# A change to a kernel

A Trainium2 kernel in raw Bass. Each change is traced through the code before it is run; then its result is given, and at the end why.

## The inputs

From the reference program:

~~~python
kernel_name = 'mk_cond_seq_d4_seqx_r4_bf9d7d'
~~~

The reference program's inputs, by name, type and shape:

~~~text
x: float32 [4, 512, 288]
cond_1152: float32 [4, 288]
L0_cond_w_adaln: float32 [288, 1728]
L0_cond_b_adaln: float32 [1728]
L0_cond_w_qkv: float32 [288, 864]
L0_cond_b_qkv: float32 [864]
L0_cond_w_proj: float32 [288, 288]
L0_cond_b_proj: float32 [288]
L0_cond_w_gate: float32 [288, 4]
L0_cond_w1: float32 [4, 288, 1152]
L0_cond_b1: float32 [4, 1152]
L0_cond_w2: float32 [4, 1152, 288]
L0_cond_b2: float32 [4, 288]
L1_cond_qkv_w: float32 [288, 864]
L1_cond_qkv_b: float32 [864]
L1_cond_out_w: float32 [288, 288]
L1_cond_out_b: float32 [288]
L1_cond_w1: float32 [288, 1152]
L1_cond_b1: float32 [1152]
L1_cond_w2: float32 [1152, 288]
L1_cond_b2: float32 [288]
L1_cond_ada_w: float32 [288, 1728]
L1_cond_ada_b: float32 [1728]
L2_cond_W_qkv: float32 [288, 864]
L2_cond_b_qkv: float32 [864]
L2_cond_W_proj: float32 [288, 288]
L2_cond_b_proj: float32 [288]
L2_cond_W_fc1: float32 [288, 1152]
L2_cond_b_fc1: float32 [1152]
L2_cond_W_fc2: float32 [1152, 288]
L2_cond_b_fc2: float32 [288]
L2_cond_W_ada: float32 [288, 1728]
L2_cond_b_ada: float32 [1728]
L3_cond_P: float32 [288, 64]
L3_cond_W: float32 [2016, 288]
L3_cond_b: float32 [2016]
~~~

## The kernel

This version passes the check below. Parts that the changes do not touch are left out, as marked.

~~~python
import concourse.bass as bass
from concourse import mybir
from contextlib import ExitStack
F32 = mybir.dt.float32
F32R = mybir.dt.float32r
BF16 = mybir.dt.bfloat16
I32 = mybir.dt.int32
ALU = mybir.AluOpType
ACT = mybir.ActivationFunctionType
AX = mybir.AxisListType
ADD = bass.bass_isa.ReduceOp.add
B, N, C = 4, 512, 288
TOK = B * N
HEADS, HD = 16, 18
HID = 4 * C
EXPERTS = 4
LAYERS = 3
P = 128
TT = N // P
NT = TOK // P
KC = C // P
TAIL = C - KC * P
# ... lines 23 to 31 stand in the diff
UNITS = B * HM
LN_EPS = 1e-6
SCALE = float(HD) ** -0.5
D3 = 64
# ... lines 36 to 43 left out
CHUNK_BANK = (2, 3, 2)
QK_BANK = (0, 1, 7)
V_SET, EXPM_SET, U_SET = 1, 2, 5
EXPM_UNIT, U_UNIT = 15, UNITS - HM
PARTS = 5
# ... lines 49 to 54 left out
def build(nc, x, cond, layers, l3_P, l3_W, l3_b, out):
    ctx = ExitStack()
    with ctx:
        BASE = (nc.sbuf_base + 31) // 32 * 32
        top = [BASE]
        def at(name, shape, dt, offset):
            return nc.alloc_sbuf_tensor_at(name, shape, dt, offset=offset)
        def new(name, shape, dt):
            size = 2 if dt == BF16 else 4
            for n in shape[1:]:
                size *= n
            t = at(name, shape, dt, top[0])
            top[0] += (size + 31) // 32 * 32
            return t
# ... lines 69 to 71 left out
        XR = new("residual", [P, NT, C], F32)
        xo = region(2 * KC * TOK * 4)
        XS = at("x_split", [P, B, 2, KC, N], F32R, xo)
        OT = at("o_t", [P, B * HG, N], F32, xo)
        XT = new("x_tail", [TB, TOK], F32R)
        ra = region(32768)
        Q6 = at("q_stack", [STK + 1, HG, 4, N], BF16, ra)
        K6 = at("k_stack", [STK + 1, HG, 4, N], BF16, ra + 16384)
        XN = [at("x_norm0", [P, TT, XNW], F32, ra), at("x_norm1", [P, TT, XNW], F32, ra + 9728)]
        OH_ = at("o_hi", [P, KC, N], F32R, ra + 5632)
# ... lines 82 to 88 stand in the diff
        L3J = at("l3_junk", [VP, C], F32, ra + 23040)
        UT0 = ra
        ID8 = at("ident8", [D3, 8, D3], F32, UT0)
        AS = at("skew_pm", [D3, 2, B, D3], F32, UT0 + 2048)
        NRM = at("skew_norm", [D3, 16], F32, UT0 + 4096)
        NBC = at("norm_rows", [B, 4 + D3], F32, UT0 + 4160)
# ... lines 95 to 97 left out
        NW = at("wy", [D3, 8, D3], F32, UT0)
        QV = at("qr_v", [96, 3, D3], F32, UT0 + 2048)
        ET = at("e_t", [D3, C], F32, UT0 + 3200)
        GG = at("u_rot", [P, KC + 1, B * D3], F32, UT0 + 4352)
        rb = region(59392)
        PE_ = at("probs", [P, TT, 4, N], F32, rb)
        VST = at("v_stage", [P, HG, TT, 4, 32], F32, rb + 32768)
        V = at("v", [P, NT, C], F32, rb + 40960)
# ... lines 106 to 112 stand in the diff
        W2H = at("w2_hi", [P, HM, C], F32R, rb + 23040)
        W2L = at("w2_lo", [P, HM, C], F32R, rb + 33408)
        TA = at("attn_branch", [P, 2, C], F32, rb + 56064)
# ... lines 116 to 127 left out
        WPT = new("wproj_tail", [TB, C], F32R)
        GMSA = new("gate_msa", [P, B, C], F32)
# ... lines 130 to 137 stand in the diff
        RSH = new("minus_half_var", [P, TT], F32)
# ... lines 139 to 143 left out
        SC = new("silu_c", [97, 3, B], F32)
        SCT = new("silu_tmp", [96, 2, 3 * B], F32)
        IDN = new("ident", [P, P], F32)
# ... lines 147 to 156 left out
        QX = new("qr_rows", [D3, 2, C], F32)
        PRAW = at("p_raw", [96, 3, D3], F32, top[0])
# ... lines 159 to 162 left out
        UO = new("skew_upper", [D3, B, D3], F32)
        RR = new("rot", [D3, 2, B, D3], F32)
# ... lines 165 to 167 left out
        UTT = new("u_t", [D3, C], F32)
        ZT = at("z_t", [D3, N], F32, ra + 22528)
        assert top[0] <= nc.sbuf_usable_end, (top[0], nc.sbuf_usable_end)
# ... lines 171 to 179 stand in the diff
            return ctx.enter_context(nc.semaphore(name))
        s_x = [sem(f"x_loaded{b}") for b in range(B)]
        s_in = sem("cond_loaded")
        s_ra = sem("raw_a_loaded")
        s_rb = sem("raw_b_loaded")
        s_wg = sem("wgate_loaded")
        s_cst = sem("constants_made")
# ... lines 187 to 192 stand in the diff
        s_gm = sem("gate_msa_loaded")
        s_gl = sem("gate_mlp_loaded")
        s_mc_ = sem("mod_cols_made")
        s_wsp = sem("weight_hi_made")
        s_wl = sem("weight_lo_made")
        s_dv = sem("vector_steps")
        s_xn = sem("x_normalised")
        s_tr = sem("x_transposed")
        s_fx = sem("x_modulated")
        s_hi = sem("x_hi_made")
        s_lo = sem("x_lo_made")
        s_qk = sem("qk_products")
        s_p1 = sem("qk_part0")
        s_r1 = sem("qk_rest")
        s_p2 = sem("qk_part1")
        s_p3 = sem("qk_part2")
        s_pd = [sem(f"qk_parts_stored{i}") for i in range(PARTS)]
        s_vm = sem("v_products")
        s_v = sem("v_copied")
        s_one = sem("ones_stored")
        s_or = sem("ones_row_loaded")
        s_ld = [sem(f"stacks_loaded{g}") for g in range(HG)]
        s_s = sem("scores_for_max")
        s_mx = sem("row_max_made")
# ... lines 217 to 248 left out
        s_pq = sem("p_turned")
        s_pt = sem("p_rows_copied")
# ... lines 251 to 260 left out
        s_out = sem("stored")
# ... lines 262 to 267 stand in the diff
            late = {1: 0, 2: 1}
# ... lines 269 to 303 left out
        split_no = {k: i for i, k in enumerate(events)}
# ... lines 305 to 322 left out
        RA, RB = loads(order_a), loads(order_b)
        def split_terms(H, L, T, XHi, XLo, XTa, wc, xc, tail):
            terms = []
            for c in range(KC):
                terms += [(H[:, c, wc], XHi[:, c, xc]), (L[:, c, wc], XHi[:, c, xc]), (H[:, c, wc], XLo[:, c, xc])]
# ... lines 328 to 335 stand in the diff
            if i == 2:
                return cols
# ... lines 338 to 342 left out
        def _(sp):
# ... lines 344 to 361 left out
            def load_w1(f):
                w1, b1, _, _ = ffn_weights(f)
                load_k288(RAW1, w1, b1, s_ra)
            def load_w2(f):
                _, _, w2, b2 = ffn_weights(f)
# ... lines 367 to 377 stand in the diff
            load_ada(0, 0)
            for b in range(B):
                sp.dma_start(XR[:, TT * b:TT * b + TT, :], x_v[b]).then_inc(s_x[b], 16)
                if b == 1:
                    sp.wait_ge(s_ra, RA["a", 0])
# ... lines 383 to 393 left out
            with nc.allow_non_contiguous_dma("columns of the condition"):
                for k in range(3):
                    sp.dma_start(SCD[:, 96 * k:96 * k + 96].rearrange("b p -> p b"), SC[0:96, k, :]).then_inc(s_scd, 16)
            for l in range(LAYERS):
                if l + 1 < LAYERS:
                    sp.wait_ge(s_wl, split_no["q", l, 3 * (KC + 1) - 1] + 1)
                    load_ada(l + 1, 0)
# ... lines 401 to 429 stand in the diff
                        store_gates(0)
                def place_max(bb, g):
                    sp.wait_ge(s_mc, 16 * l + 4 * bb + g + 1)
# ... lines 433 to 445 stand in the diff
                        store_gates(l + 1)
                        sp.wait_ge(s_mod, l + 2)
                    else:
                        sp.wait_ge(s_wl, split_no["p", l] + 1)
# ... lines 450 to 461 stand in the diff
                            beside()
                attention_loads(0, False, ffn_loads)
# ... lines 464 to 469 stand in the diff
                    if not last:
# ... lines 471 to 473 left out
                    sp.wait_ge(s_wl, split_done("2", f, HM - 1))
# ... lines 475 to 509 left out
        def _(gp):
# ... lines 511 to 566 left out
            def scale_rows():
# ... lines 568 to 580 left out
                gp.tensor_tensor(QX[:, 0, :], QX[:, 0, :], rd.to_broadcast([D3, C]), ALU.mult).then_inc(s_u, 1)
            gp.wait_ge(s_pt, 1)
            for k in range(D3):
                reflector(k)
# ... lines 585 to 598 stand in the diff
                    for raw, H in QKV_CHUNKS:
                        act.activation(qkv_cols(H, w, True), qkv_cols(raw, w, False), ACT.Copy).then_inc(s_wsp, 1)
# ... lines 601 to 622 left out
            def turned(l, s, b, chunks=range(KC + 1)):
                n = tn(l, s, b)
                for c in chunks:
                    rows = P if c < KC else T3
                    act.wait_ge(s_tr, 3 * n + c + 1)
                    if n >= 1:
                        act.wait_ge(s_lo, n)
                    src = psum[0:rows, CHUNK_BANK[c], :]
                    if s == 1:
# ... lines 632 to 638 stand in the diff
                            act.wait_ge(s_pj, NT * l + TT * b)
                        dst = OH_[:, c, :] if c < KC else OX[0:T3, :]
                    else:
                        dst = XS[:, b, 0, c, :] if c < KC else XT[0:T3, N * b:N * b + N]
# ... lines 643 to 662 stand in the diff
                    i = NT * l + TT * b + t
                    act.wait_ge(s_vm, i + 1)
                    act.activation(V[:, TT * b + t, :], psum[:, 5 + i % 2, 0:C], ACT.Copy).then_inc(s_v, 1)
            def o_t(l, i):
                act.wait_ge(s_av, 64 * l + 4 * i + 4)
                act.activation(OT[:, bass.ds(i, 1), :].rearrange("p o n -> p (o n)"), bk(6), ACT.Copy).then_inc(s_ot, 1)
            def attention(l, bb, g, first=False):
                i = 4 * bb + g
                for v in range(16):
# ... lines 672 to 680 stand in the diff
            act.activation(SCT[:, 0, :], SC[0:96, :, :].rearrange("p k b -> p (k b)"), ACT.Exp, scale=-1.0).then_inc(s_sce, 1)
            for l in range(LAYERS):
                if l == 0:
                    split_hi_qkv(l)
# ... lines 685 to 694 stand in the diff
                    act.activation(WGH[:, :, :], WGR[:, 0:KC, :], ACT.Copy)
                    act.activation(WGT[:, :], WGR[0:T3, KC, :], ACT.Copy).then_inc(s_ce, 1)
                    split_hi("p", l, RAWP, WPH, WPT, s_rb, RB["p", l])
                else:
                    split_hi_qkv(l)
                    qk_parts(l, 0)
                    qk_parts(l, 1)
                    turned(l, 0, 3)
# ... lines 703 to 709 stand in the diff
                        attention(l, bb, g)
                for g in range(1, HG):
                    attention(l, B - 1, g)
                f0, J = first_set(l), steps_of(l)
                act.wait_ge(s_ra, RA["1", f0])
# ... lines 715 to 717 left out
                for j in range(FIRST, J):
# ... lines 719 to 737 left out
                    if l == 0 and 0 <= j < UNITS and j % HM == 7:
                        act.wait_ge(s_cw, j // HM + 1)
                        tiles = slice(TT * (j // HM), TT * (j // HM + 1))
                        act.activation(CW[:, tiles, :], LG[:, tiles, :], ACT.Exp).then_inc(s_ce, 1)
                    if l + 1 < LAYERS and j == J - UNITS + P_UNIT:
                        split_hi("p", l + 1, RAWP, WPH, WPT, s_rb, RB["p", l + 1])
# ... lines 744 to 749 stand in the diff
            def last_x(b):
                for c in range(KC + 1):
                    rows = P if c < KC else TAIL
# ... lines 753 to 765 left out
        def _(pe):
            def products(dst, terms, stop=True):
                for n, (a, r) in enumerate(terms):
                    i = pe.matmul(dst, a, r, start=(n == 0), stop=(n == len(terms) - 1))
                return i
            MOD_PRODUCTS = 4 * (KC + 1) + 2
# ... lines 772 to 804 stand in the diff
                    rows = P if c < KC else T3
# ... lines 806 to 811 left out
                    if c == 2:
                        pe.wait_ge(s_fx, 3 * n + 1)
# ... lines 814 to 835 stand in the diff
                        pe.wait_ge(s_v, i - 1)
# ... lines 837 to 848 stand in the diff
                if not isinstance(need, int) or need > 0:
                    pe.wait_ge(s_mx, need)
                for j in range(2):
                    qt = 2 * (u % 2) + j
                    mm = pe.matmul(psum[:, 2 * (u % 2) + j, :], Q6[0:STK, g, u // 2, P * qt:P * qt + P], K6[0:STK, g, u // 2, :], start=True, stop=True)
# ... lines 854 to 859 stand in the diff
                    before = {0: -4, 1: -1, 2: -2, 15: 13}.get(v, v - 3)
                    pe.wait_ge(s_e, 256 * l + 16 * i + before + 1)
                kt, h = v // 4, v % 4
                pe.matmul(psum[:, score_bank(v), :], K6[0:STK + 1, g % 4, h, P * kt:P * kt + P], Q6[0:STK + 1, g % 4, h, :], start=True, stop=True).then_inc(s_st, 1)
            def use_probs(l, bb, g, kt, first):
# ... lines 865 to 870 left out
                for h in range(4):
                    mm = pe.matmul(psum[32 * h:32 * h + 32, 6, :], VST[:, g % 4, kt, h, :], PE_[:, kt, h, :],
                                   start=(kt == 0), stop=(kt == TT - 1))
                mm.then_inc(s_av, 1)
            def attention(l, bb, g, first=False, last=False):
                for u in range(8):
                    scores_t(l, bb, g, 2 * u, first)
# ... lines 878 to 885 stand in the diff
                        use_probs(l, bb, g - 1, 2 + u // 2, first)
                    if last and (g, u) in TAIL_STEPS:
# ... lines 888 to 979 left out
            def u_step(n):
# ... lines 981 to 1003 left out
                else:
                    for c in range(KC + 1):
                        rows = P if c < KC else TAIL
                        dst = psum[0:rows, 3, B * D3 * c:B * D3 * (c + 1)] if c < KC else psum[0:rows, 2, 0:B * D3]
                        mm = pe.matmul(dst, UTT[:, P * c:P * c + rows], RR[:, 0, :, :].rearrange("p b d -> p (b d)"), start=True, stop=True)
                mm.then_inc(s_pp, 1)
# ... lines 1010 to 1016 stand in the diff
# ... lines 1017 to 1019 left out
                for c in range(KC + 1):
                    rows = P if c < KC else TAIL
# ... lines 1022 to 1026 left out
            def change_last(b):
                pe.wait_ge(s_zc, b + 1)
                for t in range(TT):
                    if b == 0:
                        pe.wait_ge(s_ev, NT * len(SETS))
                    else:
                        pe.wait_ge(s_fin, TT * (b - 1) + t + 1)
                    pe.matmul(psum[:, 4 + t, 0:C], ZT[:, P * t:P * t + P], UTT[:, :], start=True, stop=True).then_inc(s_zo, 1)
# ... lines 1035 to 1050 stand in the diff
                    qkv(l, 0)
# ... lines 1052 to 1069 stand in the diff
                        attention(l, bb, g)
                for g in range(1, HG):
# ... lines 1072 to 1109 left out
        def _(dve):
            steps = [0]
            def link(i):
# ... lines 1113 to 1129 stand in the diff
                    if n < KC:
                        L, rows = WQL[:, n, :], slice(0, P)
                    else:
                        L, rows = WQT[:, :], slice(2 * TAIL, T3 + 1)
# ... lines 1134 to 1174 left out
            def low(l, s, b):
# ... lines 1176 to 1183 left out
                else:
                    H, L, T, cols = XS[:, b, 0], XS[:, b, 1], XT, slice(N * b, N * b + N)
                dve.tensor_tensor(L, FX[:, 0:KC, :], H.bitcast(F32), ALU.subtract)
                dve.wait_ge(s_hi, 3 * n + 3)
# ... lines 1188 to 1211 stand in the diff
                dve.wait_ge(s_mx, 128 * l + 8 * (i + 1))
                dve.transpose(MXT[:, g % 2, :], MX[:, g % 2, :]).then_inc(s_mc, 1)
                src = V[:, bass.ds(TT * bb, TT), 4 * HD * g:4 * HD * (g + 1)].rearrange("p t (h d) -> p t h d", d=HD)
                dst = VST[:, g, :, :, 0:HD]
                dve.tensor_copy(dst, src).then_inc(s_vs, 1)
# ... lines 1217 to 1444 left out
            first_stats(0)
# ... lines 1446 to 1466 stand in the diff
                    dve.wait_ge(s_ce, 1)
                    dve.tensor_tensor(WGL[:, :, :], WGR[:, 0:KC, :], WGH[:, :, :].bitcast(F32), ALU.subtract)
                    dve.tensor_tensor(WGT[2 * TAIL:T3, :], WGR[2 * TAIL:T3, KC, :], WGT[2 * TAIL:T3, :].bitcast(F32), ALU.subtract).then_inc(s_wl2, 1)
                    split_lo(("p", l), RAWP, WPH, WPL, WPT)
                    qkv(l, 2)
                else:
# ... lines 1473 to 1476 left out
                    qkv(l, 0, lambda: stats(B - 1, l, 0))
                    qkv(l, 1, lambda: normalise(l, 0, B - 1))
# ... lines 1479 to 1493 stand in the diff
                f0, J = first_set(l), steps_of(l)
                for j in range(FIRST, J):
# ... lines 1496 to 1512 left out
                    if j == W1_UNIT:
# ... lines 1514 to 1519 stand in the diff
                        gate_weights(j // HM)
                    if l + 1 < LAYERS and j == J - UNITS + P_UNIT:
# ... lines 1522 to 1567 left out
~~~

## The check

Each version is built for the chip and then run in the instruction-level simulator with its race detector on. The run must end, and the outputs must be finite and agree with the reference within bounds. A version can fail by a data race, a semaphore race, a deadlock, NaN or inf, wrong values, a read of memory that it has not written, or a refusal by the build. The simulator fills memory that was never written with NaN and refuses most reads of bytes that still belong to an earlier tile.

## Change 1, to the kernel above

~~~diff
--- before.py
+++ after.py
@@ -23,9 +23,11 @@
 T3 = 3 * TAIL
 TB = T3 + 2
 HG = HEADS // 4
-QM = C // 96
+QKC = 2 * C
+QN = (QKC + P - 1) // P
 HM = HID // P
 STK = 6 * HD
+MODW = 3 * C // 2
 PART_RUNS = [(0, 0, 3), (3, 1, 2), (5, 2, 1)]
 XNW = KC * P + T3
 SETS = [(0, e) for e in range(EXPERTS)] + [(1, 0), (2, 0)]
@@ -82,7 +84,7 @@
         FX = at("x_mod", [P, KC + 1, N], F32, ra + 16384)
         OL = at("o_lo", [P, KC, N], F32R, ra + 22528)
         OX = at("o_tail", [TB, N], F32R, ra + 26624)
-        QR = at("qk_r", [96, 3, N], F32, ra + 22528)
+        QR = at("qk_r", [P, 2, N], F32, ra + 28672)
         HF = at("hid_f", [P, 2, N], F32, ra + 28672)
         L3W = at("l3_w", [VP, VT_, C], F32, ra)
         SCB = at("silu_c_all", [P, B, C], F32, ra + 18432)
@@ -106,7 +108,7 @@
         WQH = at("wqkv_hi", [P, KC, 3 * C], F32R, rb)
         WQL = at("wqkv_lo", [P, KC, 3 * C], F32R, rb + 6912)
         WQT = at("wqkv_tail", [TB, 3 * C], F32R, rb + 13824)
-        PT = at("qk_parts", [96, PARTS, 3, N], BF16, rb + 17408)
+        PT = at("qk_parts", [P, PARTS, 3, N], BF16, rb + 17408)
         W1H = at("w1_hi", [P, KC, HID], F32R, rb)
         W1L = at("w1_lo", [P, KC, HID], F32R, rb + 9216)
         W1T = at("w1_tail", [TB, HID], F32R, rb + 18432)
@@ -130,8 +132,8 @@
         GMLP = new("gate_mlp", [P, B, C], F32)
         B2B = new("b2_rows", [P, 2, C], F32)
         T1 = new("branch", [P, TT, C], F32)
-        GROW = at("gate_rows", [B, 2, C], F32, top[0] - TT * C * 4)
-        MODC = new("mod_cols", [P, LAYERS, 4, KC + 1, B], F32)
+        GROW = at("mod_rows", [B, 6, C], F32, top[0] - TT * C * 4 - 2 * C * 4)
+        MODC = new("mod_cols", [P, LAYERS, KC + 1, 4, B], F32)
         MV = new("ln_stats", [P, NT, 2], F32)
         BN6 = new("bn6", [P, TT, 6], F32)
         RST = new("rstd", [P, NT], F32)
@@ -171,9 +173,9 @@
         psum = ctx.enter_context(nc.psum_tensor("psum", [P, 8, 512], F32))
         def bk(i):
             return psum[:, i, :]
-        QKD = [nc.dram_tensor(f"qk_parts_d{l}", [2, 3, B, C, N], BF16, kind="Internal").ap() for l in range(LAYERS)]
+        QKD = [nc.dram_tensor(f"qk_parts_d{l}", [3, B, QKC, N], BF16, kind="Internal").ap() for l in range(LAYERS)]
         ONED = nc.dram_tensor("ones_d", [HG, 16, P], BF16, kind="Internal").ap()
-        GD = [nc.dram_tensor(f"gates_d{l}", [2, B, C], F32, kind="Internal").ap() for l in range(LAYERS)]
+        GD = [nc.dram_tensor(f"mods_d{l}", [6, B, C], F32, kind="Internal").ap() for l in range(LAYERS)]
         VD = nc.dram_tensor("skew_d", [B, SKEW], F32, kind="Internal").ap()
         SCD = nc.dram_tensor("silu_d", [B, C], F32, kind="Internal").ap()
         def sem(name):
@@ -187,6 +189,8 @@
         s_sce = sem("exp_of_minus_c")
         s_sc = sem("silu_made")
         s_m0 = sem("first_mod_products")
+        s_mp = sem("mod_row_products")
+        s_ml = sem("mod_cols_loaded")
         s_mod = sem("mod_products")
         s_gr = sem("gate_rows_copied")
         s_gd = sem("gate_rows_stored")
@@ -262,6 +266,14 @@
         LOAD = 16 * 2 * len(PART_RUNS)
         def tn(l, s, b):
             return 12 * l + (b if s == 0 else 3 + s + 2 * b)
+        def qk_bank(b, m):
+            return QK_BANK[(QN * b + m) % 3]
+        def chunk(m):
+            return min(P, QKC - P * m)
+        def parts_in(l, b, k):
+            return (QN * (B * l + b + 1) - k + PARTS - 1) // PARTS
+        def rows_copied(l):
+            return 2 + 4 * l
         def add_unit(u):
             return 6 if u < UNITS - HM else 2
         def steps_beside(j):
@@ -328,8 +340,8 @@
             return terms + [(T[0:tail, wc], XTa[0:tail, xc])]
         def ada(l):
             return [ADA0, ADA[1]] if l == 0 else ADA
-        def gate_rows(l, g):
-            return (slice(0, B), 4 if l == 0 else 7 - g, slice(192 * g, 192 * g + C))
+        def gate_rows(g):
+            return (slice(0, B), 4, slice(192 * g, 192 * g + C))
         QKV_CHUNKS = [(RAWQ[:, c, :], WQH[:, c, :]) for c in range(KC)] + [(RAWQ[0:TB, KC, :], WQT[:, :])]
         def qkv_cols(w, i, by_channel):
             cols = w[:, C * i:C * (i + 1)]
@@ -367,11 +379,22 @@
                 sp.dma_start(RAW2, w2.rearrange("(k p) n -> p k n", p=P)).then_inc(s_rb, 16)
                 sp.dma_start(B2B[:, f % 2, :], b2.partition_broadcast(P)).then_inc(s_b2[f % 2], 16)
             def store_gates(l):
-                sp.wait_ge(s_gr, 2 * (l + 1))
-                sp.dma_start(GD[l].rearrange("g b c -> b g c"), GROW[:, :, :]).then_inc(s_gd, 16)
+                sp.wait_ge(s_gr, rows_copied(l))
+                vecs = slice(2, 6, 3) if l == 0 else slice(0, 6)
+                sp.dma_start(GD[l][vecs].rearrange("v b c -> b v c"), GROW[:, vecs, :]).then_inc(s_gd, 16)
+            def load_mods(l):
+                sp.wait_ge(s_gd, 16 * (l + 1))
+                with nc.allow_non_contiguous_dma("columns of the modulation"):
+                    for h in range(2):
+                        src = GD[l][3 * h:3 * h + 2]
+                        dst = MODC[:, l, :, 2 * h:2 * h + 2, :].rearrange("p c v b -> p c (v b)")
+                        for c in range(KC):
+                            sp.dma_start(dst[:, c, :], src[:, :, P * c:P * c + P].rearrange("v b p -> p (v b)")).then_inc(s_ml, 16)
+                        for r in range(3):
+                            sp.dma_start(dst[r * TAIL:(r + 1) * TAIL, KC, :], src[:, :, KC * P:C].rearrange("v b p -> p (v b)")).then_inc(s_ml, 16)
             def load_gate(l, g):
                 sp.wait_ge(s_gd, 16 * (l + 1))
-                sp.dma_start((GMSA, GMLP)[g][:, :, :], GD[l][g].partition_broadcast(P)).then_inc((s_gm, s_gl)[g], 16)
+                sp.dma_start((GMSA, GMLP)[g][:, :, :], GD[l][2 + 3 * g].partition_broadcast(P)).then_inc((s_gm, s_gl)[g], 16)
             with nc.allow_non_contiguous_dma("columns of the condition"):
                 for k in range(3):
                     sp.dma_start(SC[0:96, k, :], cond[:, 96 * k:96 * k + 96].rearrange("b p -> p b")).then_inc(s_in, 16)
@@ -401,29 +424,31 @@
                 def load_stacks(bb, g):
                     for j, q, count in PART_RUNS:
                         place = slice(HD * j, HD * (j + count))
-                        rows = [QKD[l][w, :, bass.ds(bb, 1), 4 * HD * g:4 * HD * (g + 1), :].rearrange("a o (d h) t -> a (o d) (h t)", h=4) for w in range(2)]
+                        rows = [QKD[l][:, bass.ds(bb, 1), C * w + 4 * HD * g:C * w + 4 * HD * (g + 1), :].rearrange("a o (d h) t -> a (o d) (h t)", h=4) for w in range(2)]
                         sp.dma_start(Q6[place, g, :, :].rearrange("p h t -> p (h t)"), rows[0][q:q + 1].to_broadcast([count, HD, 4 * N]).rearrange("a d n -> d a n")).then_inc(s_ld[g], 16)
                         sp.dma_start(K6[place, g, :, :].rearrange("p h t -> p (h t)"), rows[1][0:count].rearrange("a d n -> d a n")).then_inc(s_ld[g], 16)
                 def parts_stored(b):
-                    tiles = 2 * QM * (B * l + b + 1)
                     for i in range(PARTS):
-                        sp.wait_ge(s_pd[i], 16 * ((tiles - i + PARTS - 1) // PARTS))
+                        sp.wait_ge(s_pd[i], 16 * parts_in(l, b, i))
+                ones = ONED.rearrange("g a p -> g (a p)").rearrange("(o g) (h n) -> o g h n", o=1, h=4)
                 for b in range(B):
-                    for m in range(2 * QM):
-                        i = 2 * QM * (B * l + b) + m
+                    for m in range(QN):
+                        i = QN * (B * l + b) + m
                         sp.wait_ge(s_p3, i + 1)
-                        sp.dma_start(QKD[l][m // QM, :, b, 96 * (m % QM):96 * (m % QM) + 96, :].rearrange("a p t -> p a t"),
-                                     PT[:, i % PARTS, :, :]).then_inc(s_pd[i % PARTS], 16)
+                        sp.dma_start(QKD[l][:, b, P * m:P * m + chunk(m), :].rearrange("a p t -> p a t"),
+                                     PT[0:chunk(m), i % PARTS, :, :]).then_inc(s_pd[i % PARTS], 16)
+                        if (b, m) == (2, 2):
+                            sp.wait_ge(s_one, 16)
+                            sp.wait_ge(s_tr, 3 * tn(l, 1, 0))
+                            sp.wait_ge(s_lo, tn(l, 1, 0))
+                            parts_stored(0)
+                            load_stacks(0, 0)
+                            sp.dma_start(K6[STK:STK + 1, 0:3, :, :], ones[:, 0:3]).then_inc(s_or, 16)
+                        if (b, m) in ((3, 0), (3, 2)):
+                            load_stacks(0, 1 + m // 2)
                     if l == 0 and b == 2:
                         sp.wait_ge(s_wl, split_no["p", 0] + 1)
                         load_ada(1, 1)
-                    if b == 2:
-                        sp.wait_ge(s_one, 16)
-                        sp.wait_ge(s_tr, 3 * tn(l, 1, 0))
-                        sp.wait_ge(s_lo, tn(l, 1, 0))
-                        parts_stored(0)
-                        load_stacks(0, 0)
-                        sp.dma_start(K6[STK:STK + 1, :, :, :], ONED.rearrange("g a p -> (g a p)").rearrange("(o g h n) -> o g h n", o=1, g=HG, h=4)).then_inc(s_or, 16)
                     if l == 0 and b == 0:
                         sp.wait_ge(s_mod, 1)
                         load_k288(RAWP, layers[0]["out_w"], layers[0]["out_b"], s_rb)
@@ -433,13 +458,13 @@
                     row = Q6[STK:STK + 1, g, :, :].rearrange("o h n -> o (h n)").rearrange("o (r k p) -> o r k p", r=16, p=32)
                     for k in range(4):
                         sp.dma_start(row[:, :, k, :], MXT[32 * k:32 * k + 16, g % 2, :]).then_inc(s_mr[g % 2], 16)
-                parts_stored(B - 1)
-                load_stacks(0, 1)
-                load_stacks(0, 2)
+                load_stacks(0, 3)
+                sp.dma_start(K6[STK:STK + 1, 3:4, :, :], ones[:, 3:4]).then_inc(s_or, 16)
+                place_max(0, 0)
                 if l == 0:
                     load_gate(0, 0)
                     load_gate(0, 1)
-                place_max(0, 0)
+                parts_stored(B - 1)
                 f0 = first_set(l)
                 def ffn_loads():
                     if l + 1 < LAYERS:
@@ -450,12 +475,14 @@
                     load_w1(f0)
                     if f0 >= 2:
                         sp.wait_ge(s_ev, 16 * (f0 - 1))
+                    if l + 1 < LAYERS:
+                        sp.wait_ge(s_gd, 16 * (l + 2))
                     load_w2(f0)
                 def attention_loads(bb, last, beside=None):
                     for g in range(HG):
                         if not (last and g == 3):
                             place_max(bb + (g + 1) // 4, (g + 1) % 4)
-                        if not (last and g >= 1):
+                        if not (last and g >= 1) and not (g == 0 and beside):
                             sp.wait_ge(s_st, 256 * l + 16 * (4 * bb + g) + 1)
                             load_stacks(bb + (g + 3) // 4, (g + 3) % 4)
                         if g == 0 and beside:
@@ -464,6 +491,8 @@
                 with sp.Fori(1, B - 1) as bb:
                     attention_loads(bb, False)
                 attention_loads(B - 1, True)
+                if l + 1 < LAYERS:
+                    load_mods(l + 1)
                 for f in sets_of(l):
                     last = f == sets_of(l)[-1]
                     sp.wait_ge(s_wl, split_done("1", f, HM - 1))
@@ -585,14 +614,18 @@
             scale_rows()
         @block.scalar
         def _(act):
-            def mod_row(l, g):
+            def mod_row(g):
                 if g == 0:
-                    act.wait_ge(s_m0, 2 * l + 2)
+                    act.wait_ge(s_m0, 2)
                 else:
-                    act.wait_ge(s_mod, l + 1)
-                if g == 1:
-                    act.wait_ge(s_mc_, l + 2)
-                act.activation(GROW[:, g, :], psum[gate_rows(l, g)], ACT.Copy).then_inc(s_gr, 1)
+                    act.wait_ge(s_mod, 1)
+                    act.wait_ge(s_mc_, 2)
+                act.activation(GROW[:, 2 + 3 * g, :], psum[gate_rows(g)], ACT.Copy).then_inc(s_gr, 1)
+            def mod_rows(l):
+                rows = GROW[:, :, :].rearrange("b v c -> b (v c)")
+                for n in range(4):
+                    act.wait_ge(s_mp, 4 * (l - 1) + n + 1)
+                    act.activation(rows[:, MODW * n:MODW * n + MODW], psum[0:B, 4 + n, 0:MODW], ACT.Copy).then_inc(s_gr, 1)
             def split_hi_qkv(l):
                 act.wait_ge(s_ra, RA["q", l])
                 for w in range(3):
@@ -632,7 +665,7 @@
                         act.activation(FX[0:rows, c, :], src, ACT.Copy).then_inc(s_fx, 1)
                     else:
                         act.activation(FX[0:rows, c, :], src, ACT.Identity,
-                                       bias=MODC[0:rows, l, s, c, b:b + 1], scale=MODC[0:rows, l, s + 1, c, b:b + 1]).then_inc(s_fx, 1)
+                                       bias=MODC[0:rows, l, c, s, b:b + 1], scale=MODC[0:rows, l, c, s + 1, b:b + 1]).then_inc(s_fx, 1)
                     act.wait_ge(s_fx, 3 * n + c + 1)
                     if s == 1:
                         if b >= 1:
@@ -643,20 +676,22 @@
                     act.activation(dst, FX[0:rows, c, :], ACT.Copy).then_inc(s_hi, 1)
             def qk_part1(i):
                 act.wait_ge(s_r1, i + 1)
-                act.activation(PT[:, i % PARTS, 1, :], QR[:, i % 3, :], ACT.Copy).then_inc(s_p2, 1)
+                r = slice(0, chunk(i % QN))
+                act.activation(PT[r, i % PARTS, 1, :], QR[r, i % 2, :], ACT.Copy).then_inc(s_p2, 1)
             def qk_parts(l, b):
-                for m in range(2 * QM):
-                    i = 2 * QM * (B * l + b) + m
-                    if m == 2 * QM - 1:
+                for m in range(QN):
+                    i = QN * (B * l + b) + m
+                    if m == QN - 1 and b < B - 1:
                         values(l, b, (0, 1))
                     act.wait_ge(s_qk, i + 1)
                     if i >= PARTS:
                         act.wait_ge(s_pd[i % PARTS], 16 * (i // PARTS))
-                    act.activation(PT[:, i % PARTS, 0, :], psum[0:96, QK_BANK[i % 3], :], ACT.Copy).then_inc(s_p1, 1)
+                    act.activation(PT[0:chunk(m), i % PARTS, 0, :], psum[0:chunk(m), qk_bank(b, m), :], ACT.Copy).then_inc(s_p1, 1)
                     if b >= 1 or m >= 1:
                         qk_part1(i - 1)
                 if b == B - 1:
                     qk_part1(i)
+                    values(l, b, (0, 1))
                 values(l, b, (2, 3))
             def values(l, b, tiles):
                 for t in tiles:
@@ -672,9 +707,10 @@
                     act.wait_ge(s_st, 256 * l + 16 * i + v + 1)
                     if v % 4 == 0 and not first:
                         act.wait_ge(s_av, 64 * l + 4 * i + v // 4 - 3)
+                    if v == 8 and first:
+                        for k in range(PARTS):
+                            act.wait_ge(s_pd[k], 16 * parts_in(l, B - 1, k))
                     act.activation(PE_[:, v // 4, v % 4, :], psum[:, score_bank(v), :], ACT.Exp, scale=SCALE).then_inc(s_e, 1)
-                    if v == 3 and first and l + 1 < LAYERS:
-                        mod_row(l + 1, 1)
                     if v == 8 and not first:
                         o_t(l, 4 * bb + (g - 1))
             act.wait_ge(s_in, 48)
@@ -685,10 +721,10 @@
                     act.wait_ge(s_mc_, 1)
                     turned(l, 0, 0)
                     turned(l, 0, 1)
-                    mod_row(l, 0)
+                    mod_row(0)
                     qk_parts(l, 0)
                     turned(l, 0, 2)
-                    mod_row(l, 1)
+                    mod_row(1)
                     qk_parts(l, 1)
                     turned(l, 0, 3)
                     act.wait_ge(s_wg, 64)
@@ -703,7 +739,7 @@
                 qk_parts(l, 2)
                 qk_parts(l, 3)
                 if l + 1 < LAYERS:
-                    mod_row(l + 1, 0)
+                    mod_rows(l + 1)
                 attention(l, 0, 0, first=True)
                 with act.Fori(0, B - 1) as bb:
                     for g in range(1, HG + 1):
@@ -744,6 +780,8 @@
                     if l + 1 < LAYERS and j >= J - UNITS:
                         for b, first in enumerate(NEXT_UNIT):
                             if u == first + 2:
+                                if b == 0:
+                                    act.wait_ge(s_mc_, l + 3)
                                 turned(l + 1, 0, b, (0, 1))
                             if u == first + 3:
                                 turned(l + 1, 0, b, (2,))
@@ -772,33 +810,51 @@
             MOD_HALF = 2 * (KC + 1)
             FIRST_MODS = [*range(MOD_HALF), MOD_PRODUCTS - 2]
             LAST_MODS = [*range(MOD_HALF, 2 * MOD_HALF), MOD_PRODUCTS - 1]
-            def mod(l, n):
+            def mod(n):
                 if n == 0:
-                    pe.wait_ge(s_ra, RA["a", l])
+                    pe.wait_ge(s_ra, RA["a", 0])
                 if n == MOD_HALF:
-                    pe.wait_ge(s_rb, RB["a", l])
-                    if l == 0:
-                        pe.wait_ge(s_gr, 1)
+                    pe.wait_ge(s_rb, RB["a", 0])
+                    pe.wait_ge(s_gr, 1)
+                    pe.wait_ge(s_pt, 1)
                 if n < 4 * (KC + 1):
                     v, c = divmod(n, KC + 1)
                     vec = (0, 1, 3, 4)[v]
                     rows = P if c < KC else TAIL
-                    bank = 4 if l == 0 and n >= MOD_HALF else 6
+                    bank = 4 if n >= MOD_HALF else 6
                     place = (slice(0, rows), bank, slice(P + n * B, P + n * B + B))
                     cols = slice((vec % 3) * C + c * P, (vec % 3) * C + c * P + rows)
                 else:
                     vec = 2 + 3 * (n - 4 * (KC + 1))
-                    place = gate_rows(l, vec // 3)
+                    place = gate_rows(vec // 3)
                     cols = slice(2 * C, 3 * C)
                 for k in range(3):
                     K = 97 if k == 0 else 96
-                    w, c_ = ada(l)[vec // 3][0:K, k, cols], SC[0:K, k, :]
+                    w, c_ = ada(0)[vec // 3][0:K, k, cols], SC[0:K, k, :]
                     lhs, rhs = (w, c_) if n < 4 * (KC + 1) else (c_, w)
                     i = pe.matmul(psum[place], lhs, rhs, start=(k == 0), stop=(k == 2))
                 if n in (MOD_HALF - 1, FIRST_MODS[-1]):
                     i.then_inc(s_m0, 1)
                 if n == MOD_PRODUCTS - 1:
                     i.then_inc(s_mod, 1)
+            def mod_rows(l, u):
+                if u == 0:
+                    pe.wait_ge(s_v, NT * l)
+                    pe.wait_ge(s_ra, RA["a", l])
+                    pe.wait_ge(s_rb, RB["a", l])
+                    if l == 1:
+                        pe.wait_ge(s_gr, 2)
+                        pe.wait_ge(s_mc_, 2)
+                for j in range(12 * u // 8, 12 * (u + 1) // 8):
+                    n, k = divmod(j, 3)
+                    K = 97 if k == 0 else 96
+                    w = ada(l)[n // 2][0:K, k, MODW * (n % 2):MODW * (n % 2) + MODW]
+                    i = pe.matmul(psum[0:B, 4 + n, 0:MODW], SC[0:K, k, :], w, start=(k == 0), stop=(k == 2))
+                    if k == 2:
+                        i.then_inc(s_mp, 1)
+                if u == 7:
+                    pe.wait_ge(s_mp, 4 * l)
+                    pe.sem_inc(s_mod, 1)
             def turn(l, s, b, chunks=range(KC + 1)):
                 n = tn(l, s, b)
                 for c in chunks:
@@ -814,22 +870,25 @@
                     for t in range(TT):
                         i = pe.transpose(psum[0:rows, CHUNK_BANK[c], P * t:P * t + P], XN[n % 2][:, t, P * c:P * c + rows], IDN[:, :])
                     i.then_inc(s_tr, 1)
-            def qkv(l, b):
+            def qkv(l, b, beside=None):
                 pe.wait_ge(s_lo, tn(l, 0, b) + 1)
-                for m in range(2 * QM):
-                    i = 2 * QM * (B * l + b) + m
-                    if b == 0 and m % QM == 0:
-                        pe.wait_ge(s_wl, split_no["q", l, (KC + 1) * (m // QM + 1) - 1] + 1)
+                for m in range(QN):
+                    i = QN * (B * l + b) + m
+                    if b == 0 and m == 0:
+                        pe.wait_ge(s_wl, split_no["q", l, KC] + 1)
+                    if b == 0 and m == KC:
+                        pe.wait_ge(s_wl, split_no["q", l, 2 * KC + 1] + 1)
                     if i >= 3:
                         pe.wait_ge(s_r1, i - 2)
                     if l >= 1 and b == 0 and m == 2:
                         pe.wait_ge(s_ev, NT * (sets_of(l - 1)[-1] + 1))
-                    products(psum[0:96, QK_BANK[i % 3], :], split_terms(WQH, WQL, WQT, XS[:, b, 0], XS[:, b, 1], XT[:, N * b:N * b + N],
-                                                                        slice(96 * m, 96 * m + 96), slice(0, N), TB)).then_inc(s_qk, 1)
+                    cols = slice(P * m, P * m + chunk(m))
+                    products(psum[0:chunk(m), qk_bank(b, m), :], split_terms(WQH, WQL, WQT, XS[:, b, 0], XS[:, b, 1], XT[:, N * b:N * b + N],
+                                                                             cols, slice(0, N), TB)).then_inc(s_qk, 1)
+                    if beside and m >= 1:
+                        beside(m - 1)
                 if b == 0:
                     pe.wait_ge(s_wl, split_no["q", l, 3 * (KC + 1) - 1] + 1)
-                if l == 0 and b == 0:
-                    pe.wait_ge(s_pt, 1)
                 for t in range(TT):
                     i = NT * l + TT * b + t
                     if i >= 2:
@@ -837,12 +896,21 @@
                     terms = split_terms(WQH, WQL, WQT, XS[:, b, 0], XS[:, b, 1], XT[:, N * b:N * b + N],
                                         slice(2 * C, 3 * C), slice(P * t, P * t + P), TB)
                     products(psum[:, 5 + i % 2, 0:C], [(r, a) for a, r in terms]).then_inc(s_vm, 1)
-            def l_first_scores(bb, g, u):
-                return isinstance(bb, int) and bb == 0 and g == 0 and u == 0
+                    if beside:
+                        beside(QN - 1 + t)
+            def early_scores(l, u):
+                if u == 0:
+                    pe.wait_ge(s_fx, 3 * tn(l, 1, 0))
+                    pe.wait_ge(s_ld[0], LOAD * (B * l + 1))
+                need = 128 * l + u
+                if need > 0:
+                    pe.wait_ge(s_mx, need)
+                for j in range(2):
+                    qt = 2 * (u % 2) + j
+                    mm = pe.matmul(psum[:, 2 + j, :], Q6[0:STK, 0, u // 2, P * qt:P * qt + P], K6[0:STK, 0, u // 2, :], start=True, stop=True)
+                mm.then_inc(s_s, 1)
             def scores(l, bb, g, u):
                 i = 4 * bb + g
-                if l_first_scores(bb, g, u):
-                    pe.wait_ge(s_or, 16 * (l + 1))
                 if u == 0:
                     pe.wait_ge(s_ld[g], LOAD * B * l + LOAD * (bb + 1))
                 need = 128 * l + 8 * i + u - 1
@@ -854,6 +922,8 @@
                 mm.then_inc(s_s, 1)
             def scores_t(l, bb, g, v, first):
                 i = 4 * bb + g
+                if first and v == 0:
+                    pe.wait_ge(s_or, 32 * (l + 1))
                 if v == 0:
                     pe.wait_ge(s_mr[g % 2], 512 * l + 64 * (2 * bb + g // 2 + 1))
                 if not first or v >= 3:
@@ -878,8 +948,6 @@
                     if not (last and g >= 2):
                         scores(l, bb + (g + 2) // 4, (g + 2) % 4, u)
                     scores_t(l, bb, g, 2 * u + 1, first)
-                    if u == 4 and first and l + 1 < LAYERS:
-                        pe.wait_ge(s_gr, 2 * (l + 2))
                     if u in (5, 7):
                         use_probs(l, bb, g, u // 2 - 2, first)
                     elif u in (1, 3) and not first:
@@ -1010,7 +1078,7 @@
             def turn_p():
                 pe.wait_ge(s_p, 16)
                 for c in range(3):
-                    i = pe.transpose(psum[0:D3, 5, 96 * c:96 * c + 96], PRAW[:, c, :], IDN[0:96, 0:96])
+                    i = pe.transpose(psum[0:D3, 4, 96 * c:96 * c + 96], PRAW[:, c, :], IDN[0:96, 0:96])
                 i.then_inc(s_pq, 1)
             def turn_last(b):
                 pe.wait_ge(s_xr, NT * (len(SETS) - 1) + TT * (b + 1))
@@ -1035,16 +1103,16 @@
             pe.wait_ge(s_cst, 2)
             pe.wait_ge(s_sc, 2)
             for n in FIRST_MODS:
-                mod(0, n)
+                mod(n)
             for l in range(LAYERS):
                 if l == 0:
                     turn(l, 0, 0)
                     turn(l, 0, 1)
+                    qkv(l, 0)
                     turn_p()
-                    qkv(l, 0)
                     turn(l, 0, 2)
                     for n in LAST_MODS:
-                        mod(l, n)
+                        mod(n)
                     qkv(l, 1)
                     turn(l, 0, 3)
                 else:
@@ -1052,18 +1120,15 @@
                     qkv(l, 1)
                     turn(l, 0, 3)
                 qkv(l, 2)
-                qkv(l, 3)
-                pe.wait_ge(s_r1, 2 * QM * B * (l + 1))
-                pe.wait_ge(s_fx, 3 * tn(l, 1, 0))
-                for g in range(2):
-                    for u in range(8):
-                        scores(l, 0, g, u)
-                        if g == 0 and u == 0:
-                            pe.wait_ge(s_v, NT * (l + 1))
-                        if l + 1 < LAYERS and u < len(FIRST_MODS):
-                            mod(l + 1, (FIRST_MODS, LAST_MODS)[g][u])
+                qkv(l, 3, lambda u: early_scores(l, u))
+                pe.wait_ge(s_r1, QN * B * (l + 1))
+                for u in range(8):
+                    scores(l, 0, 1, u)
+                    if l + 1 < LAYERS:
+                        mod_rows(l + 1, u)
+                pe.wait_ge(s_v, NT * (l + 1))
                 if l + 1 < LAYERS:
-                    pe.wait_ge(s_gr, 2 * (l + 1) + 1)
+                    pe.wait_ge(s_gr, rows_copied(l + 1))
                 attention(l, 0, 0, first=True)
                 with pe.Fori(0, B - 1) as bb:
                     for g in range(1, HG + 1):
@@ -1113,17 +1178,20 @@
                 i.then_inc(s_dv, 1)
                 steps[0] += 1
                 dve.wait_ge(s_dv, steps[0])
-            def mods(l, vecs=range(4)):
-                early = l == 0 and 0 in vecs
-                dve.wait_ge(*((s_m0, 1) if early else (s_mod, l + 1)))
-                mp = psum[:, 4 if l == 0 and not early else 6, P:P + 4 * (KC + 1) * B].rearrange("p (v n) -> p v n", v=4)
-                mc = MODC[:, l, :, :, :].rearrange("p v c b -> p v (c b)")
-                shift, scale = slice(vecs[0], vecs[-1] + 1, 2), slice(vecs[1], vecs[-1] + 1, 2)
-                full, tail = slice(0, KC * B), slice(KC * B, (KC + 1) * B)
-                for to, rows, cols in ((0, P, full), *((r * TAIL, TAIL, tail) for r in range(3))):
-                    dve.tensor_copy(mc[to:to + rows, shift, cols], mp[0:rows, shift, cols])
-                    i = dve.tensor_scalar(mc[to:to + rows, scale, cols], mp[0:rows, scale, cols], 1.0, None, ALU.add)
+            def mods(vecs):
+                early = 0 in vecs
+                dve.wait_ge(*((s_m0, 1) if early else (s_mod, 1)))
+                mp = psum[:, 6 if early else 4, P:P + 4 * (KC + 1) * B].rearrange("p (v c b) -> p v c b", v=4, b=B)
+                mc = MODC[:, 0, :, :, :]
+                shift, scale = vecs
+                for to, rows, c in ((0, P, slice(0, KC)), *((r * TAIL, TAIL, slice(KC, KC + 1)) for r in range(3))):
+                    dve.tensor_copy(mc[to:to + rows, c, shift, :], mp[0:rows, shift, c, :])
+                    i = dve.tensor_scalar(mc[to:to + rows, c, scale, :], mp[0:rows, scale, c, :], 1.0, None, ALU.add)
                 i.then_inc(s_mc_, 1)
+            def mod_cols(l):
+                dve.wait_ge(s_ml, 160 * l)
+                scale = MODC[:, l, :, 1:4:2, :]
+                dve.tensor_scalar(scale, scale, 1.0, None, ALU.add).then_inc(s_mc_, 1)
             def split_lo_qkv(l, w):
                 for n, (raw, H) in enumerate(QKV_CHUNKS):
                     dve.wait_ge(s_wsp, split_no["q", l, (KC + 1) * w + n] + 1)
@@ -1188,24 +1256,31 @@
                 dve.tensor_tensor(T[TAIL:2 * TAIL, cols], FX[TAIL:2 * TAIL, KC, :], T[TAIL:2 * TAIL, cols].bitcast(F32), ALU.subtract).then_inc(s_lo, 1)
             def qk_part2(i):
                 dve.wait_ge(s_p2, i + 1)
-                dve.tensor_tensor(PT[:, i % PARTS, 2, :], QR[:, i % 3, :], PT[:, i % PARTS, 1, :], ALU.subtract).then_inc(s_p3, 1)
-            def qkv(l, b, beside=None):
-                for m in range(2 * QM):
-                    i = 2 * QM * (B * l + b) + m
-                    if beside and m == QM:
+                r = slice(0, chunk(i % QN))
+                dve.tensor_tensor(PT[r, i % PARTS, 2, :], QR[r, i % 2, :], PT[r, i % PARTS, 1, :], ALU.subtract).then_inc(s_p3, 1)
+            def qkv(l, b, beside=None, early=False):
+                for m in range(QN):
+                    i = QN * (B * l + b) + m
+                    if beside and m == KC:
                         beside()
                     dve.wait_ge(s_p1, i + 1)
-                    if i >= 3:
-                        dve.wait_ge(s_p3, i - 2)
-                    dve.tensor_tensor(QR[:, i % 3, :], psum[0:96, QK_BANK[i % 3], :], PT[:, i % PARTS, 0, :], ALU.subtract).then_inc(s_r1, 1)
+                    if i >= 2:
+                        dve.wait_ge(s_p3, i - 1)
+                    r = slice(0, chunk(m))
+                    dve.tensor_tensor(QR[r, i % 2, :], psum[r, qk_bank(b, m), :], PT[r, i % PARTS, 0, :], ALU.subtract).then_inc(s_r1, 1)
                     if b >= 1 or m >= 1:
                         qk_part2(i - 1)
+                    if early and m >= 2:
+                        row_max(l, 0, 0, m - 2, 2)
                 if b == B - 1:
                     qk_part2(i)
-            def row_max(l, bb, g, u):
+                if early:
+                    for u in range(QN - 2, 8):
+                        row_max(l, 0, 0, u, 2)
+            def row_max(l, bb, g, u, bank=None):
                 i = 4 * bb + g
                 dve.wait_ge(s_s, 128 * l + 8 * i + u + 1)
-                o = 2 * (u % 2)
+                o = 2 * (u % 2) if bank is None else bank
                 dve.tensor_reduce(MX[:, g % 2, 2 * u:2 * u + 2], psum[:, o:o + 2, :], AX.X, ALU.max, negate=True).then_inc(s_mx, 1)
             def stage(l, bb, g):
                 i = 4 * bb + g
@@ -1446,21 +1521,21 @@
             first_stats(1)
             normalise(0, 0, 0)
             normalise(0, 0, 1)
-            mods(0, (0, 1))
+            mods((0, 1))
             for l in range(LAYERS):
                 if l == 0:
                     split_lo_qkv(l, 0)
                     low(l, 0, 0)
-                    dve.wait_ge(s_pq, 1)
-                    dve.tensor_copy(QX[:, 0, :], psum[0:D3, 5, 0:C]).then_inc(s_pt, 1)
                     split_lo_qkv(l, 1)
                     split_lo_qkv(l, 2)
                     first_stats(2)
                     low(l, 0, 1)
                     qkv(l, 0, lambda: normalise(l, 0, 2))
+                    dve.wait_ge(s_pq, 1)
+                    dve.tensor_copy(QX[:, 0, :], psum[0:D3, 4, 0:C]).then_inc(s_pt, 1)
                     first_stats(3)
                     low(l, 0, 2)
-                    mods(l, (2, 3))
+                    mods((2, 3))
                     normalise(l, 0, 3)
                     qkv(l, 1)
                     low(l, 0, 3)
@@ -1479,15 +1554,11 @@
                     qkv(l, 2, lambda: low(l, 0, B - 1))
                 link(dve.memset(VST[:, :, :, :, HD:32], 0.0))
                 link(dve.memset(VST[:, :, :, :, HD:HD + 1], 1.0))
-                qkv(l, 3)
+                qkv(l, 3, early=True)
                 dve.wait_ge(s_v, NT * (l + 1))
-                for g in range(2):
-                    for u in range(8):
-                        row_max(l, 0, g, u)
-                    if g == 0:
-                        stage(l, 0, 0)
-                if l + 1 < LAYERS:
-                    mods(l + 1)
+                stage(l, 0, 0)
+                for u in range(8):
+                    row_max(l, 0, 1, u)
                 with dve.Fori(0, B - 1) as bb:
                     attention(l, bb, False)
                 attention(l, B - 1, True)
@@ -1514,6 +1585,8 @@
                         split_lo(("1", f0), RAW1, W1H, W1L, W1T)
                     if j == 0:
                         split_lo(("2", f0), RAW2, W2H, W2L, None)
+                    if j == HM // 2 and l + 1 < LAYERS:
+                        mod_cols(l + 1)
                     if l == 0 and 0 <= j < UNITS and j % HM == 5:
                         gate_ranks(j // HM)
                     if l == 0 and 0 <= j < UNITS and j % HM == 8:
~~~

### Trace

1. Hunks in order.
 - QN=5 and MODW=432 replace QM.
 - QR moves to ra+28672 with 2 slots; PT gets 128 rows.
 - GROW becomes [B,6,C], 2304 bytes lower; MODC is reordered to (c, v, b).
 - QKD and GD are reshaped; s_mp and s_ml are new.
 - SP gets strided stores, `load_mods`, earlier stack loads and a split ones row.
 - ACT gets `mod_rows`, chunked parts, `values` moved for b=3, and an s_pd wait at v==8.
 - PE gets `mod_rows` in banks 4 to 7, `early_scores` in banks 2 and 3, and turn_p in bank 4.
 - DVE gets the new `mods`, `mod_cols` and early `row_max`.

2. Chunks. QKC=576, so the chunks are 128 ×4 and 64. `i % QN` equals m, so `chunk(i % QN)` is right in both part functions. `parts_in(l,b,k)` = (5X-k+4)//5 = X with X=4l+b+1, for every k from 0 to 4. Each s_pd[k] has one store in flight, since ACT waits for `16 * (i // PARTS)` before refilling a slot.

3. Banks. `qk_bank` runs 0..19 mod 3 in a layer. i=3 waits s_r1>=1, so the bank of i-3 is free. At a layer change b=3,m=4 used index 1 and the next starts at 0; all of those were read long before. Bank 7 (index 2, m=2) keeps its s_ev wait. Weights: m=0 and m=1 use columns 0..255 behind split 2; m=2 spans 256..383 behind split 5. Both are covered.

4. QR has 4096 bytes at ra+28672..32768, the bytes of K6 group 3 and of HF. Does a stack load hit live QR? Groups 0..2 of K6 end at ra+28672. Group 3 and its ones row are loaded after the SP loop, behind `sp.wait_ge(s_p3, i + 1)` for the last tile, and s_p3 follows both readers. HF feeds products that PE issues before the next layer's qk products, and s_qk leads to s_p1 and then the QR write. Slot reuse: DVE waits s_p3>=i-1, so the part of i-2 is done.

5. Early load at (2,2). The wait s_tr>=3(12l+4) frees XN and s_lo>=12l+4 frees FX. Those counts are reached by b=3's turn and low, which do not need b=3 qk products.

6. Progress in b=3. PE issues u0 after product m=1; DVE reduces u0 at m=2, after product m=2. PE u1 waits s_mx>=1 behind product m=2, already issued. u3 (after m=4) needs the max of u2, made in DVE's m=4 trip, which needs p1 of tile 19. ACT no longer puts `values` before that copy for b=3, so no cycle forms. u4..u7 follow t=0..3; t=2 needs V copies that ACT makes after part 1 of tile 19. The last early max makes s_mx=128l+8; scores(l,0,1,0) needs 128l+7 and uses banks 0 and 1, after s_r1>=20(l+1). u=1 needs 128l+8 for banks 2 and 3.

7. Bank 4 and turn_p. FIRST_MODS leaves gate row 0 in bank 4, columns 0..287, and turn_p waits only s_p itself. Could it overwrite that row before ACT's copy? Inside qkv(0,0) PE waits s_r1 and s_v, both downstream of ACT instructions behind `mod_row(0)`. The Trainium skill gives ScalarE a strict FIFO. The later mod products wait s_pt and s_gr>=1.

8. mod_rows. j runs 0; 1,2; 3; 4,5; ...; 10,11: 12 matmuls, 4 increments of s_mp. 4×432=1728=6×288, so rows concatenate properly. PE then waits s_mp>=4l and bumps s_mod to l+1, what SP asks. Bank waits: s_v for 5 and 6, s_r1 for 7, s_gr>=2 and s_mc_>=2 for 4 the first time. s_gr is 2, 6, 10, matching `rows_copied`.

9. GROW now covers B2B (2304 bytes) and T1 (4608), together 6912 = 6×1152. The old B2B readers are behind s_ev, waited by PE in qkv. The new B2B load waits `s_gd, 16 * (l + 2)`. T1's users stand in left-out lines; the same store DMA held part of T1 before.

10. PE_ against PT: v=8 covers rb+16384..18432 and PT starts at rb+17408. ACT waits all s_pd before v=8. s_or gets 32 per layer, and scores_t waits 32(l+1). Skipping load_stacks at g==0 with `beside` matches the earlier load of (0,3).

11. load_mods counts: per h, 2 full-chunk DMAs and 3 tail DMAs, so 10 DMAs and 160, matching `160 * l`. s_mc_ goes 2, 3, 4, and ACT waits l+3. The address (c, v, b) agrees between mods, the loads and turned.

12. Which bytes do those loads write? Chunks c=0,1 get `dst[:, c, :]`, all 128 partitions. Chunk KC=2 gets `dst[r*TAIL:(r+1)*TAIL, KC, :]`, r=0..2, so partitions 0..95. Partitions 96..127 of c=2 get nothing for l=1 and 2.

13. What does mod_cols read? `scale = MODC[:, l, :, 1:4:2, :]` takes all 128 partitions and all three chunks, then tensor_scalar adds 1.0 in place. So DVE reads partitions 96..127 of c=2, v=1 and 3: 8 values on each of 32 partitions. Does another line fill them? MODC comes from `new`, with its own space. The old mods wrote tail rows only in three groups of 32, and so does the new one for layer 0. No printed line clears the tensor; a memset in left-out setup lines cannot be excluded, but nothing in the passing code needed one.

14. Does the value spread? `turned` reads MODC[0:rows] with rows=96 for c=2, so the NaN would not reach the outputs. The fault is the read itself, a value from memory never written, in layer 0's FFN at j==HM//2.

15. Ranking. Semaphore counts, banks and the overlaps that can be followed hold together. The riskiest overlap, QR on K6 group 3, is closed by the last s_p3 wait. The one fault met on every schedule is mod_cols reading the 32 unwritten tail partitions. The forecast is a refused read of never-written memory, surfacing as NaN in DVE's operand; a hidden clear or a lenient check would let the kernel through.

Verdict before the run: it reads memory that it has not written, or goes out of bounds (chance of passing: 42 in 100).

### Result

The version read memory that it had not written, or went out of bounds.

~~~text
RuntimeError: Attempt to read data for sbuf tensor mod_cols_103 (id: 60) accessed memory that's partially uninitialized
~~~

## Trying a fix

Steps 12 and 13 found this: the tensor `mod_cols_103` of the message is `MODC`, whose partitions 96 to 127 of chunk 2 `load_mods` leaves unwritten for layer 1, and `mod_cols` reads all 128. The add must keep to written rows: all for chunks 0 and 1, `T3` for the tail.

~~~diff
--- before.py
+++ after.py
@@ -1191,6 +1191,8 @@
             def mod_cols(l):
                 dve.wait_ge(s_ml, 160 * l)
-                scale = MODC[:, l, :, 1:4:2, :]
-                dve.tensor_scalar(scale, scale, 1.0, None, ALU.add).then_inc(s_mc_, 1)
+                full = MODC[:, l, 0:KC, 1:4:2, :]
+                tail = MODC[0:T3, l, KC:KC + 1, 1:4:2, :]
+                dve.tensor_scalar(full, full, 1.0, None, ALU.add)
+                dve.tensor_scalar(tail, tail, 1.0, None, ALU.add).then_inc(s_mc_, 1)
             def split_lo_qkv(l, w):
                 for n, (raw, H) in enumerate(QKV_CHUNKS):
~~~

Both adds now read only bytes that the ten loads behind `160 * l` wrote, and `turned` reads the same rows. One increment on the later add keeps `s_mc_` at 3 and 4, and `mods` already signals several DVE writes that way. The two adds touch disjoint bytes. What remains is the part of the run that the stop hid: `GROW` over all of `T1` in layer 1, and the `s_mc_` wait against `NEXT_UNIT`, whose values are left out. Chance of passing: 77 in 100.

The patched version passed the check.

The run confirms that `mod_cols` reads only written bytes once the add is split at `T3`; the patched version was not run on a chip. The patch cures the fault: both adds keep to loaded rows, at the price of one more Vector instruction in each of the two calls, and no wait is added. The forecast's two open points, `GROW` over `T1` and the `s_mc_` wait, rested on left-out lines; the check found no fault there.

## Why change 1 failed

The deciding rule is the check's own: a VectorE read that takes in unwritten bytes is refused, even where no later instruction uses the result. Before the change, `mods` filled the tail per group of `TAIL` rows and added 1.0 on the same rows, so no read went past them.

A chip would likely take no harm (not run). The Trainium skill, in its page on VectorE, describes the partitions as independent lanes, the stray result goes back to the same bytes, and `turned` reads only 96 rows of that chunk.

The trace in hindsight. The forecast before the first run named the right fault. Step 13 decided it, by setting the operand of `mod_cols` against the partitions 0 to 95 counted in step 12; 32 partitions and 8 values recount correctly. The result settles the doubt in step 13 about "a memset in left-out setup lines": none covered all of these bytes before the read. Step 9 rested on left-out lines for the users of `T1` and the readers of `B2B`; the patched version keeps that overlay, and the check found no race there. The last step's "surfacing as NaN in DVE's operand" is looser than the result, which is a refused read.

To carry over. When per-slice writes are replaced by loads and one in-place operation over the whole tensor, compare the operation's partitions, chunk by chunk, with those the loads write, above all for a short last chunk.
